# A change to a kernel

A Trainium2 kernel in raw Bass. Each change is traced through the code before it is run; then its result is given, and at the end why.

## The inputs

The reference program's inputs, by name, type and shape:

~~~text
L0_attn_x: float32 [16, 256, 128]
L0_attn_a_log: float32 [128, 16]
L0_attn_b: float32 [128, 16]
L0_attn_c: float32 [128, 16]
L0_attn_dt_w: float32 [128, 128]
L0_attn_dt_b: float32 [128]
L0_attn_conv_w: float32 [128, 1, 3]
L0_attn_conv_b: float32 [128]
L0_ffn_ln_g: float32 [128]
L0_ffn_ln_b: float32 [128]
L0_ffn_Wq: float32 [128, 1024]
L0_ffn_Wk: float32 [128, 1024]
L0_ffn_Wv: float32 [128, 1024]
L0_ffn_q_scale: float32 [16, 1, 64]
L0_ffn_k_scale: float32 [16, 1, 64]
L0_ffn_Wo: float32 [1024, 128]
L0_ffn_gate_w: float32 [128, 8]
L0_ffn_gate_b: float32 [8]
L0_ffn_w1: float32 [8, 128, 512]
L0_ffn_b1: float32 [8, 512]
L0_ffn_w2: float32 [8, 512, 128]
L0_ffn_b2: float32 [8, 128]
~~~

## The kernel

This version passes the check below. Parts that the changes do not touch are left out, as marked.

~~~python
from contextlib import ExitStack
import numpy as np
import concourse.bass as bass
from concourse import mybir
from concourse.alu_op_type import AluOpType as ALU
F32 = mybir.dt.float32
F16 = mybir.dt.float16
BF16 = mybir.dt.bfloat16
ACT = mybir.ActivationFunctionType
AX = mybir.AxisListType
NSEQ, SEQ, D = 16, 256, 128
P = 128
T = SEQ // P
H, DH = 16, 64
NP = H // 2
HD = H * DH
NE, FF = 8, 512
FC = FF // P
# ... lines 19 to 27 left out
LAST = NSEQ - 1
KG = 14
KN = 8
KO, KOA = 19, 2
KE = 9
KC = 5
def build(nc, x, a_log, b, c, dt_w, dt_b, conv_w, conv_b, ln_g, ln_b, Wq, Wk, Wv, q_scale, k_scale,
          Wo, gate_w, gate_b, w1, b1, w2, b2, out):
    ctx = ExitStack()
    with ctx:
        def sb(name, shape, dt=F32):
            return ctx.enter_context(nc.sbuf_tensor(name, shape, dt))
        def sem(name):
            return ctx.enter_context(nc.semaphore(name))
        ident = sb("ident", [P, P])
# ... lines 43 to 50 left out
        w2s = sb("w2s", [P, NE * FC, D])
        wos = sb("wos", [P, HD // P, D])
# ... lines 53 to 56 left out
        dtw = sb("dtw", [P, D])
        dtwT = sb("dtwT", [P, D])
        b1r = sb("b1r", [NE * FC, P])
        b1c = sb("b1c", [P, NE * FC])
        cols = sb("cols", [P, 8])
        lng, lnb, dtb, cb = (cols[:, n:n + 1] for n in range(4))
        half_dtb = sb("half_dtb", [P, 1])
        grow = sb("grow", [P, D])
        brow = sb("brow", [P, D])
        gbrow = sb("gbrow", [P, NE])
        gws = sb("gws", [P, NE])
        b2s = sb("b2s", [NE, D])
# ... lines 69 to 78 left out
        xin = sb("xin", [P, T, D])
        xn = sb("xn", [P, T, D])
        z = sb("z", [P, T, D])
# ... lines 82 to 105 left out
        P32 = sb("P32", [P, 3, 2, 2 * SEQ])
        rr = sb("rr", [P, 2, 2 * T])
        On = sb("On", [P, 2, T, 2 * DH])
        OT = sb("OT", [P, NP, SEQ])
# ... lines 110 to 113 left out
        z2 = sb("z2", [P, T, D])
        h2T = sb("h2T", [P, SEQ])
# ... lines 116 to 124 left out
        hid = sb("hid", [P, 2, FC, SEQ])
        acc = sb("acc", [P, T, D])
        gate_last = sb("gate_last", [P, T, P])
        acc_last = sb("acc_last", [P, T, D])
# ... lines 129 to 132 left out
        dt = sb("dt", [P, SEQ])
        u = sb("u", [P, SEQ])
        st = sb("st", [P, 2, SEQ])
        y = sb("y", [P, 2, SEQ])
        est = sb("est", [P, T, 6])
        emv = sb("emv", [P, T, 2])
        eve = sb("eve", [P, T])
        er = sb("er", [P, T])
        e1 = sb("e1", [P, T, D])
        e2 = sb("e2", [P, T, D])
        xy = sb("xy", [P, T, D])
        fin = sb("fin", [P, T, D])
        xres = sb("xres", [P, T, D])
        xb = sb("xb", [P, T, D])
        W1COLS = NE // 2 * FF
        W32 = raw[:, 0:6, :].rearrange("p a n -> p (a n)")
        W132 = hid[:, :, :, :].rearrange("p r c n -> p (r c n)")
        sel32 = P32[:, :, :, :].rearrange("p r a n -> p (r a n)")[:, 0:8 * P].rearrange("p (h k) -> p h k", h=8)
        S2 = ctx.enter_context(nc.psum_tensor("S2", [P, 2, 512], F32))
# ... lines 152 to 158 stand in the diff
            qk_ready qk_raw qk_sum n_vec n_act unit t_ready t_hi t_lo v_ready v_done
            m_ready mx_done mt_ready mt_done
            st_ready ex_done sel_done pv_done rr_done on_done ot_ready ot_done
            wo_ready wo_copied o_vec o_root o_act o_tr o_gate o_gT o_b2
            w1_ready gelu_done w2_ready acc_done
            c_vec dt_ready tanh_done a_done scan_done y_done
            y_tr e_vec e_root xb_done xy_done""".split()
        sems = {n: sem(n) for n in names}
        (d_small, d_cols, d_wq, d_wk, d_wv, d_w1, d_w2, d_wo, x_loaded, xres_loaded, fin_free,
         const_pool, const_vec, w_high, w_low, w1_high, w1_low, setup_tr, setup_vec, setup_act,
         n_const, g_vec, g_root, g_tr,
         qk_ready, qk_raw, qk_sum, n_vec, n_act, unit, t_ready, t_hi, t_lo, v_ready, v_done,
         m_ready, mx_done, mt_ready, mt_done,
         st_ready, ex_done, sel_done, pv_done, rr_done, on_done, ot_ready, ot_done,
         wo_ready, wo_copied, o_vec, o_root, o_act, o_tr, o_gate, o_gT, o_b2,
         w1_ready, gelu_done, w2_ready, acc_done,
         c_vec, dt_ready, tanh_done, a_done, scan_done, y_done,
         y_tr, e_vec, e_root, xb_done, xy_done) = (sems[n] for n in names)
        def tiles(ap):
            return ap.rearrange("(t p) d -> p t d", p=P)
        def bodies(prologue, body, tail):
            prologue()
            for i in range(NSEQ):
                body(i, older=i >= 2, old=i >= 1, new=i < LAST, newer=i < LAST - 1)
            tail()
        def from_one(eng, semaphore, value):
            if not isinstance(value, int) or value > 0:
                eng.wait_ge(semaphore, value)
        def chunk(t, kind, half):
            return 4 * half + 2 * t + kind
        def v_bank(s, j):
            return (J if s > 0 else U)[j % 2]
        def max_bank(s, p):
            return O2 if s == 0 and p % 2 == 1 else S2
        def gates_of(s):
            return gate_last if s == LAST else gate
        def sum_of(s):
# ... lines 196 to 209 stand in the diff
        @block.sync
        def _(sp):
            def load_x(s):
                if not isinstance(s, int) or s > 0:
                    sp.wait_ge(g_vec, (s - 1) * KG + 10)
                sp.dma_start(xin[:, :, :], tiles(x[s])).then_inc(x_loaded, 16)
            def load_xres(s):
# ... lines 217 to 219 left out
            def store_out(s):
                sp.wait_ge(e_vec, (s + 1) * KE)
                sp.dma_start(tiles(out[s]), fin[:, :, :]).then_inc(fin_free, 16)
# ... lines 223 to 246 left out
            def body(i, older, old, new, newer):
                if newer:
                    load_x(i + 2)
                if not old:
                    load_w1(1)
                if old:
# ... lines 253 to 255 left out
            def tail():
                store_out(LAST - 1)
                store_out(LAST)
# ... lines 259 to 261 left out
        def _(pe):
            mm, tr = nc.tensor.matmul, nc.tensor.transpose
            def turn(s):
# ... lines 265 to 267 left out
                for t in range(T):
                    tr(J[0][:, t * P:(t + 1) * P], xn[:, t, :], ident[:, :])
                for t in range(T):
                    last = tr(J[0][:, SEQ + t * P:SEQ + (t + 1) * P], z[:, t, :], ident[:, :])
                last.then_inc(g_tr, 1)
            def split(dst, t, w0, ready):
                hi, lo = hTh[:, t * P:(t + 1) * P], hTl[:, t * P:(t + 1) * P]
                mm(dst, hi, wh[:, w0:w0 + 512], start=True, stop=False)
                mm(dst, lo, wh[:, w0:w0 + 512], start=False, stop=False)
                mm(dst, hi, wl[:, w0:w0 + 512], start=False, stop=True).then_inc(ready, 1)
            def project(s, j):
                if j == 0:
                    pe.wait_ge(g_vec, (s + 1) * KG)
                if j < 2:
                    from_one(pe, mt_done, 2 * s - 1 + j)
# ... lines 283 to 286 left out
                split(J[j % 2][:, :], t, (2 * kind + half) * 512, qk_ready)
            def project_v(s, j):
                if j >= 2:
                    pe.wait_ge(v_done, s * 2 * T + j - 1)
                elif s > 0:
# ... lines 292 to 294 left out
            def turn_qk(s, n):
# ... lines 296 to 298 left out
                if n < 2 and s > 0:
                    pe.wait_ge(v_done, s * 2 * T + 3 + n)
                elif n < 2:
# ... lines 302 to 304 left out
                for a in range(2):
                    c0 = ((2 * quarter + a) % 4) * P
                    for t in range(T):
                        last = tr(J[n % 2][:, (a * T + t) * P:(a * T + t + 1) * P],
                                  raw[:, chunk(t, kind, half), c0:c0 + P], ident[:, :])
                last.then_inc(t_ready, 1)
            def scores_for_max(s, p):
                pe.wait_ge(t_hi, s * NL + 2 * (p // 2) + 2)
                if p == 0:
                    from_one(pe, ex_done, s * NP)
                    from_one(pe, wo_copied, s)
                elif s == 0:
                    from_one(pe, mx_done, 2 * (p - 1))
# ... lines 318 to 320 left out
                for t in range(T):
                    for a in range(2):
                        r = slice(a * DH, (a + 1) * DH)
                        mm(bank[:, a, t * P:(2 * t + 1) * P], QTh[r, p, t * P:(t + 1) * P],
                           KTh[r, p, 0:(t + 1) * P], start=True, stop=False, skip_group_check=True)
                for a in range(2):
                    for c0 in (0, 2 * P):
                        last = mm(bank[:, a, c0:c0 + P], identb[:, :], maskb[:, :], start=False, stop=True,
                                  skip_group_check=True)
                last.then_inc(m_ready, 1)
            def turn_max(s, g):
                pe.wait_ge(mx_done, s * 2 * NP + NP * (g + 1))
                if g == 0:
                    if not isinstance(s, int) or s < LAST:
# ... lines 335 to 338 left out
                    pe.wait_ge(tanh_done, s + 1)
                for t in range(T):
                    last = tr(J[g][:, t * P:(t + 1) * P],
                              mxn[:, t, g, :], ident[:, :])
                last.then_inc(mt_ready, 1)
            def scores(s, p):
                if p == 0:
# ... lines 346 to 353 stand in the diff
                for kb in range(T):
                    for n in range(4):
                        for a in range(2):
                            r, q = slice(a * DH, (a + 1) * DH), slice(kb * P, SEQ)
# ... lines 358 to 364 stand in the diff
                pe.wait_ge(sel_done, s * NP + p + 1)
                if p == 0:
                    pe.wait_ge(v_done, (s + 1) * 2 * T)
                if p < 2 and before:
                    pe.wait_ge(acc_done, (s - 1) * NE * T - 2 * (1 - p))
                from_one(pe, ot_done, s * NP + p - 1)
                for t in range(T):
                    for a in range(2):
                        dst = O[p % 2][:, (2 * t + a) * VW:(2 * t + a + 1) * VW]
                        for kb in range(t + 1):
                            c0 = kb * SEQ + (t - kb) * P
                            last = mm(dst, P32[:, p % 3, a, c0:c0 + P], Vx[:, kb, 2 * p + a, :],
                                      start=(kb == 0), stop=(kb == t))
                last.then_inc(pv_done, 1)
            def turn_o(s, p):
                pe.wait_ge(on_done, s * NP + p + 1)
                for t in range(T):
                    last = tr(O[p % 2][:, t * P:(t + 1) * P], On[:, p % 2, t, :], ident[:, :])
                last.then_inc(ot_ready, 1)
            def output(s):
                pe.wait_ge(ot_done, (s + 1) * NP)
                pe.wait_ge(ex_done, (s + 1) * NP)
                for t in range(T):
                    for m in range(HD // P):
                        last = mm(S2[:, 0, t * P:(t + 1) * P], OT[:, m, t * P:(t + 1) * P],
                                  wos[:, m, :], start=(m == 0), stop=(m == HD // P - 1))
                last.then_inc(wo_ready, 1)
            def turn_y(s):
                pe.wait_ge(y_done, (s + 1) * DS)
# ... lines 394 to 400 stand in the diff
                if s < LAST:
                    from_one(pe, gelu_done, s * NE * FC)
# ... lines 403 to 409 stand in the diff
                if s < LAST:
                    pe.wait_ge(xy_done, s + 1)
                for t in range(T):
                    last = mm(logits_bank(s)[:, t * NE:(t + 1) * NE], h2T[:, t * P:(t + 1) * P], gws[:, :],
                              start=True, stop=True)
                last.then_inc(o_gate, 1)
            def turn_gate(s, weighed):
                pe.wait_ge(o_vec, s * KO + 17)
                if s < LAST:
                    pe.wait_ge(ot_done, weighed)
                else:
                    pe.wait_ge(mt_done, 2 * s + 2)
                for t in range(T):
                    last = tr(gate_bank(s)[:, t * P:(t + 1) * P], gates_of(s)[:, t, :], ident[:, :])
                last.then_inc(o_gT, 1)
            def gated_b2(s):
                pe.wait_ge(o_vec, s * KO + 18)
                for t in range(T):
                    last = mm(gate_bank(s)[:, SEQ + t * P:SEQ + (t + 1) * P], gateT[0:NE, t * P:(t + 1) * P], b2s[:, :],
                              start=True, stop=True)
                last.then_inc(o_b2, 1)
# ... lines 431 to 436 stand in the diff
                        pe.wait_ge(o_vec, s * KO + 11)
                    if q >= 2 or s == LAST:
                        pe.wait_ge(gelu_done, s * NE * FC + 2 * (q - 1))
                    for m in range(2):
                        f = (2 * q + m) * P
                        dst = U[q % 2][:, m * SEQ:(m + 1) * SEQ]
                        mm(dst, w1h[:, f:f + P], hi[:, :], start=True, stop=False)
                        mm(dst, w1h[:, f:f + P], lo[:, :], start=False, stop=False)
                        last = mm(dst, w1l[:, f:f + P], hi[:, :], start=False, stop=True)
                    last.then_inc(w1_ready, 1)
            def expert_down(s, e, weighed):
                pe.wait_ge(gelu_done, s * NE * FC + FC * (e + 1))
                if s == LAST:
                    pe.wait_ge(acc_done, s * NE * T + T * (e - 1))
                elif e == 0:
                    pe.wait_ge(ot_done, weighed - 1)
                elif e == 1:
                    pe.wait_ge(o_vec, (s + 1) * KO)
                else:
                    pe.wait_ge(acc_done, s * NE * T + T * (e - 1))
                for t in range(T):
                    for m in range(FC):
                        last = mm(O[e % 2][:, t * P:(t + 1) * P], hid[:, e % 2, m, t * P:(t + 1) * P],
                                  w2s[:, e * FC + m, :], start=(m == 0), stop=(m == FC - 1))
                last.then_inc(w2_ready, 1)
            def step_sizes(s):
                pe.wait_ge(c_vec, s * KC + 3)
                pe.wait_ge(t_lo, (s + 1) * NL)
                mm(J[1][:, 0:SEQ], dtwT[:, :], xf[:, :], start=True, stop=True).then_inc(dt_ready, 1)
            def prologue():
# ... lines 467 to 469 left out
                for j in range(NJ):
                    project(0, j)
                    if j == 3:
                        pe.wait_ge(d_cols, 16 * 7)
                        tr(U[1][:, 0:D], dtw[:, :], ident[:, :])
                        pe.wait_ge(setup_vec, 1)
                        tr(U[1][:, D:D + NE * FC], b1r[:, :], ident[0:NE * FC, 0:NE * FC])
                        tr(U[1][:, D + NE * FC:D + NE * FC + NP], wcr[:, :], ident[0:NP, 0:NP]
# ... lines 478 to 487 left out
                    if n == 3:
                        project_v(0, 2)
                        project_v(0, 3)
                turn(1)
                step_sizes(0)
                turn_max(0, 0)
                pe.wait_ge(d_w2, 16)
# ... lines 495 to 502 stand in the diff
                        project(i + 1, k)
                    if 1 <= k <= NP:
                        weigh(i, k - 1, older)
                    if new and k >= NP:
                        project_v(i + 1, 2 * (k - NP))
                        project_v(i + 1, 2 * (k - NP) + 1)
                    if old and k == 0:
                        turn_y(i - 1)
                    if old and k == 3:
                        turn_z2(i - 1)
                    if old and k == 5:
                        gate_logits(i - 1)
                    if k >= 2:
                        turn_o(i, k - 2)
                    if old and k == 9:
                        expert_up(i - 1, 0)
                for m in range(NE + 2):
                    if new and m in TURN_AT:
                        turn_qk(i + 1, TURN_AT[m])
                        turn_qk(i + 1, TURN_AT[m] + 1)
                    if m == 0:
                        output(i)
                    if old and m == 1:
# ... lines 526 to 529 left out
                    if old and 1 <= m < NE:
                        expert_up(i - 1, m)
                    if old and m == 1:
                        gated_b2(i - 1)
                    if not new and m == 4:
                        turn_z2(i)
                    if not new and m == 5:
                        gate_logits(i)
# ... lines 538 to 542 left out
                    if old and 1 <= m <= NE:
# ... lines 544 to 550 left out
                    if not old and m == NE + 1:
                        pe.wait_ge(w1_low, 2)
            def tail():
                for e in range(1, NE + 1):
                    if e < NE:
                        expert_up(LAST, e)
                    expert_down(LAST, e - 1, 0)
                    if e == 2:
                        turn_y(LAST)
            bodies(prologue, body, tail)
        @block.scalar
        def _(act):
            fn = nc.scalar.activation
# ... lines 564 to 567 left out
            def inverse_root(semaphore, at, src, ln, dst, eps):
                fn(ln, src, ACT.Ln, bias=eps).then_inc(semaphore, 1)
                act.wait_ge(semaphore, at + 1)
                fn(dst, ln, ACT.Exp, scale=-0.5).then_inc(semaphore, 1)
            def copy_raw(s, j):
                act.wait_ge(qk_ready, s * NJ + j + 1)
                fn(raw[:, j, :], J[j % 2][:, :], ACT.Copy)
                from_one(act, qk_sum, s * NJ + j - 1)
                fn(sq[:, j % 2, :], J[j % 2][:, :], ACT.Square).then_inc(qk_raw, 1)
# ... lines 577 to 580 left out
            def copy_v(s, j):
                t, w = divmod(j, 2)
                act.wait_ge(v_ready, s * 2 * T + j + 1)
                if j == 0:
                    from_one(act, pv_done, s * NP)
                fn(Vx[:, t, w * 8:(w + 1) * 8, 0:DH], v_bank(s, j)[:, :].rearrange("p (h d) -> p h d", d=DH),
                   ACT.Copy, scale=1.0 / WS).then_inc(v_done, 1)
            def high(s, n):
# ... lines 589 to 591 left out
                if kind == 0:
                    fn(QTh[:, p, :], J[n % 2][:, 0:SEQ], ACT.Copy, scale=wcol[:, p:p + 1])
                    fn(QTh[:, p + 1, :], J[n % 2][:, SEQ:2 * SEQ], ACT.Copy, scale=wcol[:, p + 1:p + 2]
                       ).then_inc(t_hi, 1)
                else:
                    fn(KTh[:, p:p + 2, :].rearrange("p a q -> p (a q)"), J[n % 2][:, :], ACT.Copy).then_inc(t_hi, 1)
            def copy_max(s, g):
                act.wait_ge(mt_ready, 2 * s + g + 1)
                fn(mT[:, g, :], J[g][:, 0:SEQ], ACT.Copy).then_inc(mt_done, 1)
            def split_w1(half):
                act.wait_ge(d_w1, 16 * (half + 1))
                fn(w1h[:, half * W1COLS:(half + 1) * W1COLS], W132, ACT.Copy, scale=WS).then_inc(w1_high, 1)
            def copy_output(s):
                act.wait_ge(wo_ready, s + 1)
                from_one(act, o_tr, s)
                fn(z2[:, :, :].rearrange("p t d -> p (t d)"), S2[:, 0, 0:SEQ], ACT.Copy).then_inc(wo_copied, 1)
            def gate_exps(s):
                act.wait_ge(o_vec, s * KO + 14)
                for t in range(T):
                    fn(ge[:, t, :], gl[:, t, :], ACT.Exp, accum_out=gs[:, t:t + 1]).then_inc(o_act, 1)
# ... lines 612 to 618 stand in the diff
                    from_one(act, wo_ready, s)
                fn(OT[:, p, :], O[p % 2][:, 0:SEQ], ACT.Copy).then_inc(ot_done, 1)
            def decay(s, d):
                if d == 0:
                    act.wait_ge(c_vec, s * KC + 5)
                fn(aexp[:, d, :], dt[:, :], ACT.Exp, scale=negA[:, d:d + 1]).then_inc(a_done, 1)
            def step_tanh(s):
                act.wait_ge(dt_ready, s + 1)
                fn(th[:, :], J[1][:, 0:SEQ], ACT.Tanh, bias=half_dtb[:, :], scale=0.5
                   ).then_inc(tanh_done, 1)
            def gelus(s, e):
                for q in (2 * e, 2 * e + 1):
# ... lines 631 to 633 left out
                    for m in range(2):
                        f = 2 * q + m
                        fn(hid[:, e % 2, f % FC, :], U[q % 2][:, m * SEQ:(m + 1) * SEQ],
                           ACT.Gelu_apprx_tanh, bias=b1c[:, f:f + 1], scale=1.0 / WS).then_inc(gelu_done, 1)
            def prologue():
# ... lines 639 to 646 left out
                fn(wh[:, 0:HD], W32[:, 0:HD], ACT.Copy, scale=WS).then_inc(w_high, 1)
                act.wait_ge(d_wk, 16)
                fn(wh[:, HD:2 * HD], W32[:, HD:2 * HD], ACT.Copy, scale=WS).then_inc(w_high, 1)
                act.wait_ge(d_wv, 16)
                fn(wh[:, 2 * HD:3 * HD], W32[:, 2 * HD:3 * HD], ACT.Copy, scale=WS).then_inc(w_high, 1)
                for j in range(NJ):
# ... lines 653 to 655 left out
                    if j == 0:
                        act.wait_ge(d_small, 16 * 10)
                        fn(spt[:, 0, :], al[:, :], ACT.Abs).then_inc(setup_act, 1)
                    if j == 1:
                        act.wait_ge(setup_act, 1)
                        fn(spt[:, 1, :], spt[:, 0, :], ACT.Exp, scale=-1.0).then_inc(setup_act, 1)
                    if j == 2:
                        act.wait_ge(setup_act, 2)
                        fn(spt[:, 2, :], spt[:, 1, :], ACT.Ln, bias=1.0).then_inc(setup_act, 1)
# ... lines 665 to 678 left out
            def body(i, older, old, new, newer):
                for k in range(NP + 2):
# ... lines 681 to 698 left out
                    if old and k == 7:
# ... lines 700 to 706 left out
                for m in range(NE + 2):
                    if not old and m in (2, 6):
                        split_w1(m // 4)
                    if old and m == 0:
# ... lines 711 to 720 left out
                    if old and 1 <= m < NE:
# ... lines 722 to 727 left out
            def tail():
                for e in range(NE):
                    gelus(LAST, e)
            bodies(prologue, body, tail)
        @block.gpsimd
        def _(pool):
# ... lines 734 to 737 left out
            def root_o(s):
                pool.wait_ge(o_vec, s * KO + 5)
                nc.gpsimd.tensor_tensor(orr[:, :], ove[:, :], minus_half[:, 0:T], ALU.pow).then_inc(o_root, 1)
            def root_e(s):
                pool.wait_ge(e_vec, s * KE + 5)
                nc.gpsimd.tensor_tensor(er[:, :], eve[:, :], minus_half[:, 0:T], ALU.pow).then_inc(e_root, 1)
            def units(s, half, n):
# ... lines 745 to 748 left out
                nc.gpsimd.tensor_tensor(
                    group, group, nr[:, j * 8:(j + 1) * 8].unsqueeze(2).broadcast_to([P, 8, DH]),
                    ALU.mult).then_inc(unit, 1)
            def select(s, p):
                pool.wait_ge(ex_done, s * NP + p + 1)
                diagonal = P32[:, p % 3, :, :].rearrange("p a (n q) -> p (a n) q", q=SEQ)[:, :, 0:P]
# ... lines 755 to 757 left out
            def x_bias(s):
                pool.wait_ge(xres_loaded, 16 * (s + 1))
                from_one(pool, xy_done, s)
                nc.gpsimd.tensor_tensor(xb[:, :, :], xres[:, :, :],
                                        brow[:, :].unsqueeze(1).broadcast_to([P, T, D]), ALU.add
                                        ).then_inc(xb_done, 1)
            def prologue():
                nc.gpsimd.memset(minus_half[:, :], -0.5).then_inc(n_const, 1)
                nc.gpsimd.memset(ident[:, :], 0.0).then_inc(const_pool, 1)
# ... lines 767 to 769 left out
                nc.gpsimd.affine_select(out=ident[:, :], in_=ident[:, :], compare_op=ALU.not_equal, fill=1.0,
# ... lines 771 to 783 left out
                pool.wait_ge(n_const, 1)
                root_g(0)
                root_g(1)
            def body(i, older, old, new, newer):
                for k in range(NP + 1):
                    if old and k == 0:
                        root_o(i - 1)
                    if k < NP:
                        select(i, k)
                    if older and k == 0:
                        root_e(i - 2)
                    if old and k == 0:
                        x_bias(i - 1)
                    if newer and k == 4:
                        root_g(i + 2)
                    if new and k in (6, 7):
                        units(i + 1, 0, 2 * k - 12)
                        units(i + 1, 0, 2 * k - 11)
                if new:
                    for n in range(4):
                        units(i + 1, 1, n)
            def tail():
                x_bias(LAST)
                root_o(LAST)
                root_e(LAST - 1)
                root_e(LAST)
            bodies(prologue, body, tail)
        @block.vector
        def _(dve):
            V = nc.vector
            def stats(semaphore, src, st6):
# ... lines 815 to 821 left out
            def normalise(semaphore, done, dst, src, mv, r):
                dve.wait_ge(semaphore, done)
                for t in range(T):
                    V.tensor_scalar(dst[:, t, :], src(t), mv[:, t, 0:1], r[:, t:t + 1],
                                    ALU.subtract, ALU.mult).then_inc(semaphore, 1)
            def g_step(s, n):
# ... lines 828 to 831 left out
                elif n == 1:
                    aggregate(g_vec, at + 2, gst, gmv)
                elif n == 2:
                    dve.wait_ge(g_vec, at + 4)
                    V.tensor_scalar(gve[:, 0, :], gmv[:, :, 1], LN_EPS, None, ALU.add).then_inc(g_vec, 1)
                    V.tensor_scalar(gve[:, 1, :], gmv[:, :, 1], 1.0 + LN_EPS, LN_EPS * LN_EPS, ALU.mult, ALU.add
                                    ).then_inc(g_vec, 1)
                elif n == 6:
                    from_one(dve, g_tr, s)
# ... lines 841 to 843 left out
                elif n == 7:
                    dve.wait_ge(g_tr, s + 1)
                    V.tensor_copy(xnT[:, 1:SEQ + 1], J[0][:, 0:SEQ]).then_inc(g_vec, 1)
                    V.tensor_scalar(hT[:, :], J[0][:, SEQ:2 * SEQ], lng, lnb, ALU.mult, ALU.add
                                    ).then_inc(g_vec, 1)
                elif n == 8:
# ... lines 850 to 854 left out
            def qk_sums(s, j):
                dve.wait_ge(qk_raw, s * NJ + j + 1)
                V.tensor_reduce(ssq[:, j * 8:(j + 1) * 8], sq[:, j % 2, :].rearrange("p (h d) -> p h d", d=DH),
                                AX.X, ALU.add).then_inc(qk_sum, 1)
            def norm_step(s, half, n):
                at = s * KN + half * KN // 2
                h = slice(half * NJ * 4, (half + 1) * NJ * 4)
                if n == 0:
                    dve.wait_ge(qk_sum, s * NJ + (half + 1) * NJ // 2)
                    V.tensor_scalar(nve[:, h], ssq[:, h], L2_EPS * WS * WS, None, ALU.add).then_inc(n_vec, 1)
                elif n == 1:
                    dve.wait_ge(n_act, s * 4 + half * 2 + 2)
                    dve.wait_ge(n_vec, at + 1)
                    V.scalar_tensor_tensor(nu[:, h], ny[:, h], -0.5, nve[:, h], ALU.mult, ALU.mult
                                           ).then_inc(n_vec, 1)
                elif n == 2:
                    dve.wait_ge(n_vec, at + 2)
                    V.tensor_tensor(nw[:, h], nu[:, h], ny[:, h], ALU.mult).then_inc(n_vec, 1)
                else:
                    dve.wait_ge(n_vec, at + 3)
                    V.scalar_tensor_tensor(nr[:, h], nw[:, h], 1.5, ny[:, h], ALU.add, ALU.mult
                                           ).then_inc(n_vec, 1)
            def units(s, half, n):
# ... lines 878 to 881 left out
                V.tensor_tensor(group, group, nr[:, j * 8:(j + 1) * 8].unsqueeze(2).broadcast_to([P, 8, DH]),
                                ALU.mult).then_inc(unit, 1)
            def low(s, n):
# ... lines 885 to 887 left out
                if kind == 0:
                    V.scalar_tensor_tensor(QTl[:, p, :], J[n % 2][:, 0:SEQ], wcol[:, p:p + 1], QTh[:, p, :],
                                           ALU.mult, ALU.subtract)
                    V.scalar_tensor_tensor(QTl[:, p + 1, :], J[n % 2][:, SEQ:2 * SEQ], wcol[:, p + 1:p + 2],
                                           QTh[:, p + 1, :], ALU.mult, ALU.subtract).then_inc(t_lo, 1)
                else:
                    V.tensor_tensor(KTl[:, p:p + 2, :].rearrange("p a q -> p (a q)"), J[n % 2][:, :],
                                    KTh[:, p:p + 2, :].rearrange("p a q -> p (a q)"), ALU.subtract
                                    ).then_inc(t_lo, 1)
            def maxima(s, p):
                dve.wait_ge(m_ready, s * NP + p + 1)
                if p == 0:
                    from_one(dve, mt_ready, 2 * s)
# ... lines 901 to 904 left out
            def divide(s, p):
                dve.wait_ge(pv_done, s * NP + p + 1)
                heads = O[p % 2][:, 0:2 * T * VW].rearrange("p (h d) -> p h d", d=VW)
                V.reciprocal(rr[:, p % 2, :].unsqueeze(2), heads[:, :, DH:DH + 1]).then_inc(rr_done, 1)
                dve.wait_ge(rr_done, s * NP + p + 1)
                from_one(dve, ot_ready, s * NP + p - 1)
                V.tensor_tensor(On[:, p % 2, :, :].rearrange("p t (a d) -> p (t a) d", d=DH), heads[:, :, 0:DH],
                                rr[:, p % 2, :].unsqueeze(2).broadcast_to([P, 2 * T, DH]), ALU.mult
                                ).then_inc(on_done, 1)
            def o_step(s, n):
                at = s * KO
                src = lambda t: z2[:, t, :]
                if n == 0:
                    dve.wait_ge(wo_copied, s + 1)
                    stats(o_vec, src, ost)
                elif n == 1:
                    aggregate(o_vec, at + 2, ost, omv)
                elif n == 2:
                    dve.wait_ge(o_vec, at + 4)
                    V.tensor_scalar(ove[:, :], omv[:, :, 1], LN_EPS, None, ALU.add).then_inc(o_vec, 1)
                elif n == 5:
                    dve.wait_ge(o_root, s + 1)
# ... lines 927 to 933 stand in the diff
                    V.tensor_copy(split_h2(s)[0][:, :], h2T[:, :]).then_inc(o_vec, 1)
                elif n == 8:
                    dve.wait_ge(o_vec, at + 9)
                    V.tensor_tensor(split_h2(s)[1][:, :], h2T[:, :], split_h2(s)[0][:, :], ALU.subtract).then_inc(o_vec, 1)
                elif n == 9:
                    dve.wait_ge(o_gate, s + 1)
                    V.tensor_tensor(gl[:, :, :], logits_bank(s).rearrange("p (t e) -> p t e", t=T),
                                    gbrow[:, :].unsqueeze(1).broadcast_to([P, T, NE]), ALU.add
                                    ).then_inc(o_vec, 1)
                elif n == 10:
                    dve.wait_ge(o_vec, at + 11)
                    V.tensor_reduce(gm[:, :], gl[:, :, :], AX.X, ALU.max).then_inc(o_vec, 1)
                elif n == 11:
                    dve.wait_ge(o_vec, at + 12)
                    for t in range(T):
                        V.tensor_scalar(gl[:, t, :], gl[:, t, :], gm[:, t:t + 1], None, ALU.subtract
                                        ).then_inc(o_vec, 1)
                elif n == 12:
                    dve.wait_ge(o_act, (s + 1) * KOA)
                    V.reciprocal(grs[:, :], gs[:, :]).then_inc(o_vec, 1)
                elif n == 13:
                    dve.wait_ge(o_vec, at + 15)
                    for t in range(T):
                        V.tensor_scalar(gates_of(s)[:, t, 0:NE], ge[:, t, :], grs[:, t:t + 1], None, ALU.mult
                                        ).then_inc(o_vec, 1)
                elif n == 14:
                    dve.wait_ge(o_gT, s + 1)
                    V.tensor_copy(gateT[:, :], gate_bank(s)[:, 0:SEQ]).then_inc(o_vec, 1)
                else:
                    dve.wait_ge(o_b2, s + 1)
                    V.tensor_copy(sum_of(s)[:, :, :].rearrange("p t d -> p (t d)"), gate_bank(s)[:, SEQ:2 * SEQ]
                                  ).then_inc(o_vec, 1)
            def add_expert(s, e):
                dve.wait_ge(w2_ready, s * NE + e + 1)
                for t in range(T):
                    if e > 0:
                        dve.wait_ge(acc_done, s * NE * T + (e - 1) * T + t + 1)
                    elif t == 0:
                        dve.wait_ge(o_vec, (s + 1) * KO)
                    V.scalar_tensor_tensor(sum_of(s)[:, t, :], O[e % 2][:, t * P:(t + 1) * P],
                                           gates_of(s)[:, t, e:e + 1], sum_of(s)[:, t, :], ALU.mult, ALU.add
                                           ).then_inc(acc_done, 1)
            def convolve(s, n):
                if n == 0:
                    V.tensor_scalar(cv[:, 0, :], xnT[:, 1:SEQ + 1], cols[:, 5:6], cb, ALU.mult, ALU.add
                                    ).then_inc(c_vec, 1)
                else:
                    dve.wait_ge(c_vec, s * KC + n)
                    V.scalar_tensor_tensor((cv[:, 1, :], xf[:, :])[n - 1], xnT[:, 2 * n - 2:2 * n - 2 + SEQ],
                                           cols[:, 2 * n + 2:2 * n + 3], cv[:, n - 1, :], ALU.mult, ALU.add
                                           ).then_inc(c_vec, 1)
            def step_inputs(s, n):
                if n == 0:
                    dve.wait_ge(tanh_done, s + 1)
                    half = 0.5 * (DT_MAX - DT_MIN)
                    V.tensor_scalar(dt[:, :], th[:, :], half, half + DT_MIN, ALU.mult, ALU.add
                                    ).then_inc(c_vec, 1)
                else:
                    dve.wait_ge(c_vec, s * KC + 4)
                    V.tensor_tensor(u[:, :], dt[:, :], xf[:, :], ALU.mult).then_inc(c_vec, 1)
            def scan(s, d):
# ... lines 995 to 997 left out
                from_one(dve, y_done, s * DS + d - 1)
                V.tensor_tensor_scan(st[:, d % 2, :], aexp[:, d, :], u[:, :], 0.0, ALU.mult, ALU.add
                                     ).then_inc(scan_done, 1)
            def add_state(s, d):
                dve.wait_ge(scan_done, s * DS + d + 1)
                if d == 0:
                    from_one(dve, y_tr, s - 1)
                    V.tensor_scalar(y[:, s % 2, :], st[:, 0, :], bc[:, 0:1], None, ALU.mult).then_inc(y_done, 1)
                else:
                    dve.wait_ge(y_done, s * DS + d)
                    V.scalar_tensor_tensor(y[:, s % 2, :], st[:, d % 2, :], bc[:, d:d + 1], y[:, s % 2, :],
                                           ALU.mult, ALU.add).then_inc(y_done, 1)
            def e_step(s, n):
                at = s * KE
                if n == 0:
                    dve.wait_ge(acc_done, (s + 1) * NE * T)
                    stats(e_vec, lambda t: sum_of(s)[:, t, :], est)
                elif n == 1:
                    aggregate(e_vec, at + 2, est, emv)
                elif n == 2:
                    dve.wait_ge(e_vec, at + 4)
                    V.tensor_scalar(eve[:, :], emv[:, :, 1], LN_EPS, None, ALU.add).then_inc(e_vec, 1)
                elif n == 5:
                    dve.wait_ge(e_root, s + 1)
                    normalise(e_vec, at + 5, e1, lambda t: sum_of(s)[:, t, :], emv, er)
                elif n == 6:
                    dve.wait_ge(e_vec, at + 7)
                    V.tensor_tensor(e2[:, :, :], e1[:, :, :],
                                    grow[:, :].unsqueeze(1).broadcast_to([P, T, D]), ALU.mult
                                    ).then_inc(e_vec, 1)
                else:
                    dve.wait_ge(e_vec, at + 8)
                    dve.wait_ge(fin_free, 16 * (s + 1))
                    dve.wait_ge(xy_done, s + 1)
                    V.tensor_tensor(fin[:, :, :], e2[:, :, :], xy[:, :, :], ALU.add).then_inc(e_vec, 1)
            def add_y(s):
# ... lines 1034 to 1041 stand in the diff
                V.memset(eps_l2[:, :], L2_EPS * WS * WS)
                V.memset(xnT[:, :], 0.0)
                V.memset(gate[:, :, :].rearrange("p t e -> p (t e)"), 0.0)
                V.memset(gate_last[:, :, :].rearrange("p t e -> p (t e)"), 0.0)
                V.memset(mxn[:, :, :, :].rearrange("p t g c -> p (t g c)"), 0.0)
                V.memset(Vx[:, :, :, :].rearrange("p t h d -> p (t h d)"), 1.0)
                dve.wait_ge(const_pool, 7)
                V.tensor_copy(identb[:, :], ident[:, :]).then_inc(const_vec, 1)
# ... lines 1050 to 1053 left out
                for n in range(3):
# ... lines 1055 to 1059 left out
                    V.scalar_tensor_tensor(wl[:, n * HD:(n + 1) * HD], W32[:, n * HD:(n + 1) * HD], WS,
                                           wh[:, n * HD:(n + 1) * HD], ALU.mult, ALU.subtract).then_inc(w_low, 1)
                dve.wait_ge(d_small, 16 * 10)
                V.scalar_tensor_tensor(wcr[:, :], qsr[:, :], QK_SCALE, ksr[:, :], ALU.mult, ALU.mult
                                       ).then_inc(setup_vec, 1)
                V.tensor_scalar(half_dtb[:, :], dtb, 0.5, None, ALU.mult)
                V.tensor_tensor(bc[:, :], bs[:, :], cs[:, :], ALU.mult)
                for j in range(NJ):
# ... lines 1068 to 1070 left out
                    if j == 3:
                        dve.wait_ge(setup_tr, 1)
                        V.tensor_copy(dtwT[:, :], U[1][:, 0:D])
                        V.tensor_copy(wcol[:, :], U[1][:, D + NE * FC:D + NE * FC + NP])
                        V.tensor_copy(b1c[:, :], U[1][:, D:D + NE * FC]).then_inc(setup_vec, 1)
                        norm_step(0, 0, 0)
                    if j == 4:
                        dve.wait_ge(setup_act, 3)
                        V.scalar_tensor_tensor(spt[:, 3, :], al[:, :], 0.0, spt[:, 2, :], ALU.max, ALU.add
                                               ).then_inc(setup_vec, 1)
                    if j == 5:
                        dve.wait_ge(setup_vec, 3)
                        V.tensor_scalar(negA[:, :], spt[:, 3, :], -1.0, None, ALU.mult).then_inc(setup_vec, 1)
# ... lines 1084 to 1104 left out
                    g_step(1, n)
                step_inputs(0, 0)
                step_inputs(0, 1)
            def split_w1(half):
                dve.wait_ge(w1_high, half + 1)
                V.scalar_tensor_tensor(w1l[:, half * W1COLS:(half + 1) * W1COLS], W132, WS,
                                       w1h[:, half * W1COLS:(half + 1) * W1COLS], ALU.mult, ALU.subtract
                                       ).then_inc(w1_low, 1)
            E_AT = {0: (0, 1, 2), 2: (5, 6), 3: (7,)}
            G_AT = {0: (0, 1), 3: (2,)}
            O_AT = {1: (5,), 4: (6, 7), 5: (8,), 6: (9, 10, 11), 8: (12, 13)}
            O_LAST_AT = {2: (0, 1, 2), 3: (5,), 4: (6, 7, 8), 5: (9, 10, 11), 7: (12, 13), 8: (14,), 9: (15,)}
            SCAN_AT = {1: 0, 3: 1, 5: 2, 6: 3, 8: 4, 9: 5}
            def body(i, older, old, new, newer):
                for k in range(NP + 2):
                    if k >= 2:
                        divide(i, k - 2)
                    if new and k >= 2:
                        qk_sums(i + 1, k - 2)
                    if new and k == 5:
                        norm_step(i + 1, 0, 0)
                    if k == 6:
                        scan(i, SCAN_AT[k])
                        add_state(i, SCAN_AT[k])
                    if new and k == 6:
                        norm_step(i + 1, 0, 1)
                        norm_step(i + 1, 0, 2)
                        norm_step(i + 1, 0, 3)
                    if new and k == 9:
                        norm_step(i + 1, 1, 0)
                    if older:
                        for n in E_AT.get(k, ()):
                            e_step(i - 2, n)
                    if old and k == 4:
                        add_y(i - 1)
                    if old:
                        for n in O_AT.get(k, ()):
                            o_step(i - 1, n)
                    if newer:
                        for n in G_AT.get(k, ()):
                            g_step(i + 2, n)
                    if k in SCAN_AT and k != 6:
                        scan(i, SCAN_AT[k])
                        add_state(i, SCAN_AT[k])
                for m in range(NE + 2):
                    if old and m == 2:
                        o_step(i - 1, 15)
                    if old and m >= 2:
# ... lines 1153 to 1165 left out
                    if old and m == 1:
# ... lines 1167 to 1183 left out
                    if not old and m in (2, 6):
# ... lines 1185 to 1200 left out
            def tail():
                E_TAIL = {0: (0, 1, 2), 1: (5, 6), 2: (7,)}
                for e in range(NE):
                    for n in E_TAIL.get(e, ()):
                        e_step(LAST - 1, n)
                    add_expert(LAST, e)
                    if e == 2:
                        add_y(LAST)
                for n in (0, 1, 2, 5, 6, 7):
                    e_step(LAST, n)
# ... lines 1211 to 1227 left out
~~~

## The check

Each version is built for the chip and then run in the instruction-level simulator with its race detector on. The run must end, and the outputs must be finite and agree with the reference within bounds. A version can fail by a data race, a semaphore race, a deadlock, NaN or inf, wrong values, a read of memory that it has not written, or a refusal by the build. The simulator fills memory that was never written with NaN and refuses most reads of bytes that still belong to an earlier tile.

## Change 1, to the kernel above

~~~diff
--- before.py
+++ after.py
@@ -152,7 +152,8 @@
         O2 = ctx.enter_context(nc.psum_tensor("O2", [P, 2, 512], F32))
         O = [O2[:, n, :] for n in range(2)]
         J = [ctx.enter_context(nc.psum_tensor(f"J{n}", [P, 512], F32)) for n in range(2)]
-        U = [ctx.enter_context(nc.psum_tensor(f"U{n}", [P, 512], F32)) for n in range(2)]
+        U2 = ctx.enter_context(nc.psum_tensor("U2", [P, 2, 512], F32))
+        U = [U2[:, n, :] for n in range(2)]
         names = """d_small d_cols d_wq d_wk d_wv d_w1 d_w2 d_wo x_loaded xres_loaded fin_free
             const_pool const_vec w_high w_low w1_high w1_low setup_tr setup_vec setup_act
             n_const g_vec g_root g_tr
@@ -196,14 +197,18 @@
             return acc_last if s == LAST else acc
         def split_h2(s):
             return (hTh, hTl) if s == LAST else (h2h, h2l)
+        def score_bank(p):
+            return U2 if p % 2 == 1 else S2
         def z2_bank(s):
-            return J[0][:, 0:SEQ] if s == LAST else U[0][:, 0:SEQ]
+            return (J[0][:, 0:SEQ].rearrange("p (t d) -> p t d", t=T) if s == LAST
+                    else S2[:, :, 512 - P:512])
         def logits_bank(s):
-            return J[0][:, SEQ:SEQ + T * NE] if s == LAST else U[1][:, 0:T * NE]
+            return J[0][:, SEQ:SEQ + T * NE] if s == LAST else U2[:, 1, 512 - P:512 - P + T * NE]
         def gate_bank(s):
             return J[1] if s == LAST else O[1]
         def y_bank(s):
-            return S2[:, 1, 0:SEQ] if s == LAST else U[1][:, 0:SEQ]
+            return (S2[:, 1, 0:SEQ].rearrange("p (t d) -> p t d", t=T) if s == LAST
+                    else U2[:, :, 512 - P:512])
         TURN_AT = {0: 0, 1: 2, 3: 4, 4: 6}
         MAX_AT = {1 + p: (p,) for p in range(NP)}
         block = ctx.enter_context(nc.Block())
@@ -346,8 +351,10 @@
                     pe.wait_ge(t_lo, (s + 1) * NL)
                     pe.wait_ge(mx_done, (s + 1) * 2 * NP)
                     pe.wait_ge(mt_done, 2 * s + 1)
-                else:
-                    pe.wait_ge(ex_done, s * NP + p)
+                elif p == 1:
+                    from_one(pe, gelu_done, (s - 1) * NE * FC)
+                else:
+                    pe.wait_ge(ex_done, s * NP + p - 1)
                 if p == NP // 2:
                     pe.wait_ge(mt_done, 2 * s + 2)
                 g, hh = divmod(2 * p, 8)
@@ -358,7 +365,7 @@
                             keys = (sel[r, hh + a, :], KTh[r, p, kb * P:(kb + 1) * P],
                                     KTh[r, p, kb * P:(kb + 1) * P], KTl[r, p, kb * P:(kb + 1) * P])[n]
                             queries = (mT[r, g, q], QTh[r, p, q], QTl[r, p, q], QTh[r, p, q])[n]
-                            last = mm(S2[:, a, kb * SEQ:kb * P + SEQ], keys, queries,
+                            last = mm(score_bank(p)[:, a, kb * SEQ:kb * P + SEQ], keys, queries,
                                       start=(n == 0), stop=(n == 3), skip_group_check=True)
                 last.then_inc(st_ready, 1)
             def weigh(s, p, before):
@@ -394,7 +401,7 @@
                 if s < LAST:
                     from_one(pe, gelu_done, s * NE * FC)
                 for t in range(T):
-                    last = tr(y_bank(s)[:, t * P:(t + 1) * P], y[:, s % 2, t * P:(t + 1) * P], ident[:, :])
+                    last = tr(y_bank(s)[:, t, :], y[:, s % 2, t * P:(t + 1) * P], ident[:, :])
                 last.then_inc(y_tr, 1)
             def turn_z2(s):
                 pe.wait_ge(o_vec, s * KO + 7)
@@ -403,7 +410,7 @@
                 else:
                     pe.wait_ge(mt_done, 2 * s + 1)
                 for t in range(T):
-                    last = tr(z2_bank(s)[:, t * P:(t + 1) * P], z2[:, t, :], ident[:, :])
+                    last = tr(z2_bank(s)[:, t, :], z2[:, t, :], ident[:, :])
                 last.then_inc(o_tr, 1)
             def gate_logits(s):
                 pe.wait_ge(o_vec, s * KO + 8)
@@ -431,6 +438,8 @@
             def expert_up(s, e):
                 hi, lo = split_h2(s)
                 for q in (2 * e, 2 * e + 1):
+                    if q == 0 and s < LAST:
+                        pe.wait_ge(ex_done, (s + 2) * NP)
                     if q == 0:
                         pe.wait_ge(o_vec, s * KO + 10)
                     elif q == 1:
@@ -495,8 +504,9 @@
                 pe.wait_ge(d_wo, 16)
             def body(i, older, old, new, newer):
                 for k in range(NP + 2):
-                    if k < NP:
+                    if k < NP and k % 2 == 0:
                         scores(i, k)
+                        scores(i, k + 1)
                     if k == 0:
                         turn_max(i, 1)
                     if new and k < NP:
@@ -612,7 +622,7 @@
             def exps(s, p):
                 act.wait_ge(st_ready, s * NP + p + 1)
                 from_one(act, pv_done, s * NP + p - 2)
-                fn(P32[:, p % 3, :, 0:SEQ + P], S2[:, :, 0:SEQ + P], ACT.Exp).then_inc(ex_done, 1)
+                fn(P32[:, p % 3, :, 0:SEQ + P], score_bank(p)[:, :, 0:SEQ + P], ACT.Exp).then_inc(ex_done, 1)
             def copy_ot(s, p):
                 act.wait_ge(ot_ready, s * NP + p + 1)
                 if p == 0:
@@ -927,7 +937,7 @@
                     normalise(o_vec, at + 5, z2, src, omv, orr)
                 elif n == 6:
                     dve.wait_ge(o_tr, s + 1)
-                    V.tensor_scalar(h2T[:, :], z2_bank(s), lng, lnb, ALU.mult, ALU.add
+                    V.tensor_scalar(h2T[:, :].rearrange("p (t d) -> p t d", t=T), z2_bank(s), lng, lnb, ALU.mult, ALU.add
                                     ).then_inc(o_vec, 1)
                 elif n == 7:
                     dve.wait_ge(o_vec, at + 8)
@@ -1034,8 +1044,7 @@
                 dve.wait_ge(xb_done, s + 1)
                 dve.wait_ge(y_tr, s + 1)
                 from_one(dve, e_vec, s * KE)
-                V.tensor_tensor(xy[:, :, :].rearrange("p t d -> p (t d)"), y_bank(s),
-                                xb[:, :, :].rearrange("p t d -> p (t d)"), ALU.add).then_inc(xy_done, 1)
+                V.tensor_tensor(xy[:, :, :], y_bank(s), xb[:, :, :], ALU.add).then_inc(xy_done, 1)
             def prologue():
                 V.memset(pad[:, :], 0.0).then_inc(fin_free, 16)
                 V.memset(eps_ln[:, :], LN_EPS)
~~~

### Trace

1. The diff, in order:
   - `U` becomes two views of `U2`, one per bank.
   - `score_bank(p)` gives S2 for even p and U2 for odd p.
   - `z2_bank` for s<LAST moves to S2 columns 384:512 of both banks.
   - `logits_bank` moves to U2 bank 1, columns 384:400.
   - `y_bank` moves to U2 columns 384:512 of both banks.
   - `scores`: p=1 waits on `gelu_done`, p>=2 on `ex_done >= s*NP + p - 1`.
   - The scores matmul writes `score_bank(p)`.
   - `turn_y` and `turn_z2` index `[:, t, :]`.
   - `expert_up` q=0 gains a wait on `ex_done`.
   - The PE body issues two scores at each even k.
   - `exps` reads `score_bank(p)`.
   - `o_step` 6 and `add_y` use 3-D views.

2. PSUM space. S2, O2, J0, J1 and U2 take 2+2+1+1+2 = 8 banks, the same as before. `U[n]` is still 512 fp32, one bank. Closed.

3. Shapes. z2_bank is [P,2,128] in both arms, and the h2T view is [P,2,128]. y_bank is [P,2,128], as are xy and xb. `tensor_tensor` in `add_y` has one PSUM input, and z2 has one. The logits slice is [P,16], rearranged to (t e). All are fp32 and legal.

4. Bytes of the scores. kb=0 writes columns 0:256 and kb=1 writes 256:384 of each bank. `exps` reads 0:384. The new banks start at 384, so no byte is shared. `start=True` clears only bits in the bank, and finished transposes keep their data. Wrong values do not arise here.

5. Could a second score overwrite an unread one? p=2 writes S2 after `ex_done >= s*NP+1`, so exps(0) has finished. p=3 writes U2 after s*NP+2, so exps(1) has finished. p=7 waits for s*NP+6, which covers exps(5). Closed for both banks.

6. Could the p=1 write meet an expert's use of U? For s=i, experts of i-2 end in body i-1, and `gelu_done >= (i-1)*NE*FC` covers them. For i=0 and i=1 the value is not positive, so nothing is waited on. V projections use J for s>0. For s=0 they use U in the prologue, where the ACT order is partly left out; scores(0,0) first waits for all of `t_lo` and `mx_done`. The deciding ACT lines are not printed.

7. Could the paired issue deadlock? At k=2 PE issues scores 2 and 3 before weigh(1). Score 3 needs exps(1), which needs `pv_done >= s*NP-1`, met by the previous sequence. At k=6 score 7 needs exps(5), which needs pv_done s*NP+3, so weigh(2), issued at k=3. At k=4, score 5 needs exps(3), whose pv_done value s*NP+1 is weigh(0). Closed.

8. The new wait in `expert_up(i-1, 0)` at k=9 asks for `ex_done >= (i+1)*NP`, all exps of i. exps(7) needs pv_done i*NP+5, issued at k=5. It can be met, and it guards U[0] and U[1] against exps(7).

9. Are the writes of z2 at k=3 apart from ACT's reads of S2? Order on PE: scores 2, 3 at k=2, then at k=3 project, weigh(i,2), `turn_z2(i-1)`. weigh(i,2) waits `sel_done >= i*NP+3`, and select(i,2) waits `ex_done >= i*NP+3`. exps(2), the last reader of S2, has finished. This write is clean.

10. Is DVE's read of z2 apart from PE's next scores? DVE reads `z2_bank` in o_step 6 at its k=4, after divide(i,2) and `add_y(i-1)`. PE goes from turn_z2 to turn_o(i,1) to scores(i,4), which writes S2 columns 0:384. Its printed waits are `ex_done >= i*NP+3` and `mt_done >= 2*i+2`. Neither follows from o_step 6. turn_o(i,1) needs only divide(i,1), earlier in DVE's k=3. The first PE wait on the read is gate_logits, `o_vec >= s*KO + 8`, at k=5, after scores 4 and 5. So a DVE read and a PE write of both S2 banks are unordered. The bytes differ, but the Trainium skill's PSUM page says that two engines on one bank and quadrant collide even at disjoint columns, and that the guard must be by bank.

11. The same question for y. At k=0 (i>=1), PE issues scores(i,0), scores(i,1), turn_max, project, `turn_y(i-1)`. scores(i,1) filled U2, and ACT's exps(i,1) reads both U2 banks after `st_ready`. turn_y writes U2 columns 384:512. Its printed waits are `y_done >= i*DS` and `gelu_done >= (i-1)*NE*FC`; both concern the preceding sequence's work. No weigh stands between them at k=0, so nothing printed waits for exps(i,1). PE write and ACT read share the banks, unordered. This is met at i=1.

12. The read of y. `add_y(i-1)` runs in DVE's k=4 on U2. scores(i,3) at PE k=2 writes U2, and DVE's divide(i,2) before add_y follows it. scores(i,5) at PE k=4 has only `ex_done >= i*NP+4`, which does not name `xy_done`. At i=15 exps(i,3) also reads U2 without an order against add_y. Further unordered pairs.

13. Logits. gate_logits at k=5 writes U2 bank 1 after weigh(i,4), which proves only exps(4). exps(i,5) may be reading U2. o_step 9 reads it at DVE k=6, with scores(i,7) issued by PE at k=6 behind `ex_done >= i*NP+6`. The same kind again.

14. Before the change, z2 and logits had U[0] and U[1] while scores had S2, so no score or exp shared their banks. Steps 10 to 13 therefore come from the new placement.

15. Weighing. Values, bytes, space and slots all hold in the printed lines. The first fault to be expected is a bank conflict in sequence 1: turn_y against exps(1) in U2, then z2's read against scores(4) in S2. These are unordered on every schedule, and the timings lie close. The remaining doubt is whether disjoint columns of one bank count for the check; it names bank conflicts among data races, so a data race is forecast.

Verdict before the run: it fails with a data race (chance of passing: 24 in 100).

### Result

The version failed with a data race.

~~~text
PsumBankConflict: PSUM bank conflict (core 0): Activation READ(U2) and the earlier PE WRITE(U2) both use PSUM bank 6, partitions 0-31, and nothing orders them: the earlier instruction is PE instruction #533 and engine Activation is only synchronized with PE instructions through #529.
Prior Instruction I-851 :  PE Matmult wait:S[y_done]>=16 out=[dt.float32@U2_set+384:[[1024, 128], [1, 128]]] in=[dt.float32@ident_set:[[128, 128], [1, 128]], dt.float32@y_set:[[512, 128], [1, 128]]] start_tensor_calc=True stop_tensor_calc=True is_transpose=True tile_size=(128, 128) tile_position=(0, 0) 
Current Instruction I-10890 : ACT Activation wait:S[pv_done]>=7 out=[dt.float32@P32_set+1024:[[3072, 128], [512, 2], [1, 384]]] in=[dt.float32@U2_set:[[1024, 128], [512, 2], [1, 384]], 0, 1, 0] func=ActivationFunctionType.Exp  update:S[ex_done]++1
~~~

## Trying a fix

Step 11 found this. Activation I-10890 is exps(1,1), since `pv_done>=7` is 8+1-2; PE I-851 is turn_y(0), known by `y_done>=16`, in U2 at +384. Bank orders are missing at steps 10, 12 and 13 too, and `add_y` sits too late for the k=0 slot.

~~~diff
--- before.py
+++ after.py
@@ -358,4 +358,8 @@
                 if p == NP // 2:
                     pe.wait_ge(mt_done, 2 * s + 2)
+                    from_one(pe, xy_done, s)
+                    from_one(pe, o_vec, (s - 1) * KO + 8)
+                if p == NP - 1:
+                    from_one(pe, o_vec, (s - 1) * KO + 11)
                 g, hh = divmod(2 * p, 8)
                 for kb in range(T):
@@ -400,4 +404,6 @@
                 pe.wait_ge(y_done, (s + 1) * DS)
                 if s < LAST:
+                    pe.wait_ge(ex_done, (s + 1) * NP + 4)
+                if s < LAST:
                     from_one(pe, gelu_done, s * NE * FC)
                 for t in range(T):
@@ -415,4 +421,6 @@
             def gate_logits(s):
                 pe.wait_ge(o_vec, s * KO + 8)
+                if s < LAST:
+                    pe.wait_ge(ex_done, (s + 1) * NP + 6)
                 if s < LAST:
                     pe.wait_ge(xy_done, s + 1)
@@ -517,12 +525,12 @@
                         project_v(i + 1, 2 * (k - NP))
                         project_v(i + 1, 2 * (k - NP) + 1)
-                    if old and k == 0:
-                        turn_y(i - 1)
                     if old and k == 3:
                         turn_z2(i - 1)
+                    if k >= 2:
+                        turn_o(i, k - 2)
+                    if old and k == 3:
+                        turn_y(i - 1)
                     if old and k == 5:
                         gate_logits(i - 1)
-                    if k >= 2:
-                        turn_o(i, k - 2)
                     if old and k == 9:
                         expert_up(i - 1, 0)
@@ -1122,5 +1130,5 @@
             E_AT = {0: (0, 1, 2), 2: (5, 6), 3: (7,)}
             G_AT = {0: (0, 1), 3: (2,)}
-            O_AT = {1: (5,), 4: (6, 7), 5: (8,), 6: (9, 10, 11), 8: (12, 13)}
+            O_AT = {1: (5,), 4: (6, 7), 5: (8, 9), 6: (10, 11), 8: (12, 13)}
             O_LAST_AT = {2: (0, 1, 2), 3: (5,), 4: (6, 7, 8), 5: (9, 10, 11), 7: (12, 13), 8: (14,), 9: (15,)}
             SCAN_AT = {1: 0, 3: 1, 5: 2, 6: 3, 8: 4, 9: 5}
~~~

`turn_y` now follows exps(3), `gate_logits` follows exps(5), and scores 4 and 7 follow the DVE reads, so each bank passes between engines under a wait. The slots close before the next score into their banks. The new risk is a deadlock: scores(4) needs DVE's k=4, whose `qk_sums` needs copy_raw(2), likely before exps(4) in the left-out ACT lines. Moving o_step 9 to k=5 keeps scores(7) clear of `n_act`. A pass is likely. Chance of passing: 82 in 100.

The patched version passed the check.

The patch cures the conflict, and the run, not made on a chip, shows no deadlock from the guessed place of `copy_raw` in left-out lines. No hunk was tested alone. The `xy_done` waits in `scores` and `gate_logits` add nothing, since `add_y` precedes o_step 6 on DVE. Paired scores over two banks remain, but in every sequence after sequence 0 scores(4) no longer overlaps exps(3), nor scores(6) exps(5).

## Why change 1 failed

Two engines on one PSUM bank and quadrant need an order, whatever columns they use: so the checker's message and the Trainium skill's PSUM page. Before the change, y, z2 and logits of every sequence but the last lay in U[0] and U[1], while scores and exps kept to S2. By that page, overlapping accesses on a chip would raise an error notification and mostly give the reader wrong data.

The trace in hindsight. The forecast was right, and step 11 decided it by naming the pair and i=1. Its words "both concern the preceding sequence's work" are false for `gelu_done`: (i-1)*32 counts experts through sequence i-2, and at i=1 the value is 0, so no wait is issued. The result settles step 15's doubt about disjoint columns. That step's words "it names bank conflicts among data races" are false: the check as printed lists a data race and does not mention bank conflicts. The pairs of steps 10, 12 and 13 were not reported in any run. They are inferred: no printed wait orders them, but left-out ACT lines could order the pairs with `exps`. The patched version orders them all. Step 6 stayed open on left-out ACT lines; the patched version adds nothing there and passed, so the check found no conflict at that place.

To carry over. When scratch results move into spare columns of a PSUM bank that another engine reads or writes, check for an order between every pair of engines on that bank and quadrant, in both directions, because disjoint columns do not separate them.
